# Startup reordered: second-layer weights staged and split in column-chunk pieces, with per-chunk waits replacing one global wait

A Trainium2 kernel in raw Bass, reviewed for correctness before it was run.

## The reference

~~~python
import numpy as np
import jax
import jax.numpy as jnp
def _softmax(x, axis=-1):
    return jax.nn.softmax(x, axis=axis)
def _gelu(x):
    return jax.nn.gelu(x, approximate=True)
def _silu(x):
    return jax.nn.silu(x)
def _sigmoid(x):
    return jax.nn.sigmoid(x)
def _layernorm(x, axis=-1, eps=1e-05):
    m = jnp.mean(x, axis=axis, keepdims=True)
    v = jnp.var(x, axis=axis, keepdims=True)
    return (x - m) / jnp.sqrt(v + eps)
def _scatter_add(tgt, idx, src, axis=0):
    return tgt.at[idx].add(src)
def _segment_sum(src, seg, n):
    return jax.ops.segment_sum(src, seg, n)
kernel_name = 'mk_rec_standalone_d1_rec_r8_a02c5e'
def setup_inputs(seed: int=0):
    np.random.seed(seed)
    _w = jnp.asarray
    def _rec_inputs():
        import jax
        import jax.numpy as jnp
        _rk = jax.random.key(seed)
        r_d_onehot = jax.random.bernoulli(jax.random.fold_in(_rk, 1), 0.1429, (1024, 7)).astype(jnp.float32)
        r_cat_b_ix = jax.random.randint(jax.random.fold_in(_rk, 2), (1024,), 9, 9999, jnp.int32)
        r_hvb_ix = jnp.stack([jax.random.randint(jax.random.fold_in(jax.random.fold_in(_rk, 3), 0), (1024,), 34, 49994, jnp.int32), jax.random.randint(jax.random.fold_in(jax.random.fold_in(_rk, 3), 1), (1024,), 31, 49999, jnp.int32), jax.random.randint(jax.random.fold_in(jax.random.fold_in(_rk, 3), 2), (1024,), 7, 6250, jnp.int32), jax.random.randint(jax.random.fold_in(jax.random.fold_in(_rk, 3), 3), (1024,), 5, 49901, jnp.int32), jax.random.randint(jax.random.fold_in(jax.random.fold_in(_rk, 3), 4), (1024,), 13, 49967, jnp.int32), jax.random.randint(jax.random.fold_in(jax.random.fold_in(_rk, 3), 5), (1024,), 7, 6249, jnp.int32), jax.random.randint(jax.random.fold_in(jax.random.fold_in(_rk, 3), 6), (1024,), 3, 49969, jnp.int32), jax.random.randint(jax.random.fold_in(jax.random.fold_in(_rk, 3), 7), (1024,), 11, 49979, jnp.int32)], axis=1)
        r_hvf_ix = jnp.stack([jax.random.randint(jax.random.fold_in(jax.random.fold_in(_rk, 4), 0), (1024,), 9, 49998, jnp.int32), jax.random.randint(jax.random.fold_in(jax.random.fold_in(_rk, 4), 1), (1024,), 41, 49957, jnp.int32), jax.random.randint(jax.random.fold_in(jax.random.fold_in(_rk, 4), 2), (1024,), 10, 49996, jnp.int32), jax.random.randint(jax.random.fold_in(jax.random.fold_in(_rk, 4), 3), (1024,), 18, 49972, jnp.int32), jax.random.randint(jax.random.fold_in(jax.random.fold_in(_rk, 4), 4), (1024,), 4, 49975, jnp.int32), jax.random.randint(jax.random.fold_in(jax.random.fold_in(_rk, 4), 5), (1024,), 1, 49949, jnp.int32), jax.random.randint(jax.random.fold_in(jax.random.fold_in(_rk, 4), 6), (1024,), 2, 49935, jnp.int32), jax.random.randint(jax.random.fold_in(jax.random.fold_in(_rk, 4), 7), (1024,), 32, 6249, jnp.int32)], axis=1)
        r_hvb_top = 0.00241105 + 0.999324 * jax.random.normal(jax.random.fold_in(_rk, 5), (1024, 256), jnp.float32)
        r_hvf_top = -0.00245836 + 0.999122 * jax.random.normal(jax.random.fold_in(_rk, 6), (1024, 256), jnp.float32)
        return (r_d_onehot, r_cat_b_ix, r_hvb_ix, r_hvf_ix, r_hvb_top, r_hvf_top)
    r_d_onehot, r_cat_b_ix, r_hvb_ix, r_hvf_ix, r_hvb_top, r_hvf_top = _rec_inputs()
    def _L0_rec_setup():
        import jax, jax.numpy as jnp
        import numpy as np
        B, NNZ = (256, 8)
        CAT_V, HVEC_V = (1250, 6250)
        SYN, SEM = (128, 256)
        HIDDEN, OUT = (1024, 1250)
        def _multi_hot(ix, vocab):
            rows = jnp.arange(ix.shape[0])[:, None]
            return jnp.zeros((ix.shape[0], vocab), dtype=jnp.float32).at[rows, ix].set(1.0)
        key = jax.random.key(seed)
        ks = jax.random.split(key, 12)
        d_onehot = jax.nn.one_hot(jax.random.randint(ks[0], (B,), 0, 7), 7, dtype=jnp.float32)
        cat_b_ix = jax.random.randint(ks[1], (B,), 0, CAT_V)
        hvb_ix = jax.random.randint(ks[2], (B, NNZ), 0, HVEC_V)
        hvf_ix = jax.random.randint(ks[3], (B, NNZ), 0, HVEC_V)
        hvb_top = jax.random.normal(ks[4], (B, SEM), dtype=jnp.float32)
        hvf_top = jax.random.normal(ks[5], (B, SEM), dtype=jnp.float32)
        cat_embeds = jax.random.normal(ks[6], (CAT_V, SYN), dtype=jnp.float32) * 0.02
        hvec_embeds = jax.random.normal(ks[7], (HVEC_V, SEM), dtype=jnp.float32) * 0.02
        in_dim = 7 + SYN + 2 * SEM
        W1 = jax.random.normal(ks[8], (HIDDEN, in_dim), dtype=jnp.float32) / np.sqrt(in_dim)
        b1 = jnp.zeros((HIDDEN,), dtype=jnp.float32)
        W2 = jax.random.normal(ks[9], (OUT, HIDDEN), dtype=jnp.float32) / np.sqrt(HIDDEN)
        b2 = jnp.zeros((OUT,), dtype=jnp.float32)
        return {'d_onehot': d_onehot, 'cat_b_ix': cat_b_ix, 'hvb_ix': hvb_ix, 'hvf_ix': hvf_ix, 'hvb_top': hvb_top, 'hvf_top': hvf_top, 'cat_embeds': cat_embeds, 'hvec_embeds': hvec_embeds, 'W1': W1, 'b1': b1, 'W2': W2, 'b2': b2}
    _L0_rec_all = _L0_rec_setup()
    _L0_rec_in = {k: v for k, v in _L0_rec_all.items() if k in ('cat_embeds', 'hvec_embeds', 'W1', 'b1', 'W2', 'b2')}
    del _L0_rec_all
    return {'r_d_onehot': r_d_onehot, 'r_cat_b_ix': r_cat_b_ix, 'r_hvb_ix': r_hvb_ix, 'r_hvf_ix': r_hvf_ix, 'r_hvb_top': r_hvb_top, 'r_hvf_top': r_hvf_top, 'L0_rec_cat_embeds': _L0_rec_in['cat_embeds'], 'L0_rec_hvec_embeds': _L0_rec_in['hvec_embeds'], 'L0_rec_W1': _L0_rec_in['W1'], 'L0_rec_b1': _L0_rec_in['b1'], 'L0_rec_W2': _L0_rec_in['W2'], 'L0_rec_b2': _L0_rec_in['b2']}
def reference(r_d_onehot, r_cat_b_ix, r_hvb_ix, r_hvf_ix, r_hvb_top, r_hvf_top, L0_rec_cat_embeds, L0_rec_hvec_embeds, L0_rec_W1, L0_rec_b1, L0_rec_W2, L0_rec_b2):
    import jax
    import jax.numpy as jnp
    def _L0_rec_ref(d_onehot, cat_b_ix, hvb_ix, hvf_ix, hvb_top, hvf_top, cat_embeds, hvec_embeds, W1, b1, W2, b2):
        import jax, jax.numpy as jnp
        import numpy as np
        B, NNZ = (256, 8)
        CAT_V, HVEC_V = (1250, 6250)
        SYN, SEM = (128, 256)
        HIDDEN, OUT = (1024, 1250)
        def _multi_hot(ix, vocab):
            rows = jnp.arange(ix.shape[0])[:, None]
            return jnp.zeros((ix.shape[0], vocab), dtype=jnp.float32).at[rows, ix].set(1.0)
        cat_b_embed = cat_embeds[cat_b_ix]
        hvb_mat = _multi_hot(hvb_ix, hvec_embeds.shape[0])
        hvf_mat = _multi_hot(hvf_ix, hvec_embeds.shape[0])
        hvb_embed = hvb_mat @ hvec_embeds + hvb_top
        hvf_embed = hvf_mat @ hvec_embeds + hvf_top
        x = jnp.concatenate([cat_b_embed, hvb_embed, hvf_embed, d_onehot], axis=1)
        x = jax.nn.relu(x @ W1.T + b1)
        x = x @ W2.T + b2
        return jax.nn.log_softmax(x, axis=1)
    y = _L0_rec_ref(r_d_onehot, r_cat_b_ix, r_hvb_ix, r_hvf_ix, r_hvb_top, r_hvf_top, L0_rec_cat_embeds, L0_rec_hvec_embeds, L0_rec_W1, L0_rec_b1, L0_rec_W2, L0_rec_b2)
    return y
_drawn_inputs = setup_inputs
def setup_inputs(seed=0):
    import zlib
    import numpy as np
    out = dict(_drawn_inputs(seed))
    spreads = {'L0_rec_b1': (0.0, 0.8), 'L0_rec_b2': (0.0, 0.581)}
    factors = {'r_d_onehot': 8.0, 'L0_rec_cat_embeds': 64.0, 'L0_rec_hvec_embeds': 23.5}
    for name, (base, spread) in spreads.items():
        noise = np.random.default_rng([zlib.crc32(name.encode()), seed]).standard_normal(out[name].shape)
        drawn = base * np.exp(spread * noise) if base else spread * noise
        out[name] = jnp.asarray(drawn.astype(out[name].dtype))
    for name, factor in factors.items():
        out[name] = (out[name] * factor).astype(out[name].dtype)
    return out
~~~

## The kernel before

This version passed the check below.

~~~python
import concourse.bass as bass
from concourse import mybir
from contextlib import ExitStack
F32, F32R, I32, BF16 = mybir.dt.float32, mybir.dt.float32r, mybir.dt.int32, mybir.dt.bfloat16
ALU = mybir.AluOpType
ACT = mybir.ActivationFunctionType
AX = mybir.AxisListType
P = 128
BATCH, NNZ = 1024, 8
SYN, SEM = 128, 256
CAT_V, HVEC_V = 1250, 6250
HIDDEN, OUT = 1024, 1250
NDIR = 7
TILES = BATCH // P
NIX = 2 * NNZ + 1
XK = (SYN + 2 * SEM) // P
HK = HIDDEN // P
NC1 = 512
NCH = 3
CW = 418
OUTP = NCH * CW
TAIL = NDIR + 1
LO_ROW = 64
TAILK = LO_ROW + TAIL
MARK = 8192.0
PADB = -3.0e38
XA = SYN + SEM
SLOTS = NNZ + 1
def build(nc, ix_d, oneh_d, hvb_top, hvf_top, cat_tab, hvec_tab, w1t, w1tail_d, w2t, b2_d, out):
    with ExitStack() as ctx:
        def sb(name, shape, dt=F32):
            return ctx.enter_context(nc.sbuf_tensor(name, shape, dt))
        def pb(name, shape):
            return ctx.enter_context(nc.psum_tensor(name, shape, F32))
        def sem(name):
            return ctx.enter_context(nc.semaphore(name))
        w1_hi = sb("w1_hi", [P, XK, HIDDEN], F32R)
        w1_lo = sb("w1_lo", [P, XK, HIDDEN], F32R)
        w1_tail = sb("w1_tail", [TAILK, HIDDEN], F32R)
        w2_hi = sb("w2_hi", [P, HK, OUTP], F32R)
        w2_lo = sb("w2_lo", [P, HK, OUTP], F32R)
        b2_all = sb("b2_all", [P, OUTP])
        identity = sb("identity", [P, P])
        rows = sb("rows", [P, 3, OUTP])
        ix_raw = sb("ix_raw", [P, TILES, NIX], I32)
        ix_f = sb("ix_f", [P, TILES, NIX])
        ix_neg = sb("ix_neg", [P, TILES, NIX])
        ix_key = sb("ix_key", [P, TILES, NIX])
        ix_sort = sb("ix_sort", [P, TILES, 2 * NNZ])
        ix_bad = sb("ix_bad", [P, TILES, 2 * NNZ])
        ix_dup = sb("ix_dup", [P, TILES, 2, NNZ])
        ix_all = sb("ix_all", [P, TILES, NIX], I32)
        ix_now = sb("ix_now", [P, 2, NIX], I32)
        w1_tail_raw = sb("w1_tail_raw", [TAILK, HIDDEN])
        got = [sb("got_b", [P, SLOTS * SEM]), sb("got_f", [P, SLOTS * SEM])]
        got_cat = sb("got_cat", [P, SYN])
        x_sum = sb("x_sum", [P, 2, XK * P])
        x_hi = sb("x_hi", [P, XK * P], F32R)
        x_lo = sb("x_lo", [P, XK * P], F32R)
        oneh = sb("oneh", [TAILK, BATCH])
        x_tail = sb("x_tail", [TAILK, 2, P], F32R)
        h_act = sb("h_act", [P, HIDDEN])
        h_hi = sb("h_hi", [P, 2, HIDDEN], F32R)
        h_lo = sb("h_lo", [P, 2, HIDDEN], F32R)
        exps = sb("exps", [P, OUTP], BF16)
        maxes = sb("maxes", [P, 2, NCH])
        neg_max = sb("neg_max", [P, 2])
        exp_sum = sb("exp_sum", [P, 2])
        log_sum = sb("log_sum", [P, 2])
        turned = pb("turned", [P, 2 * NC1])
        hid = pb("hid", [P, HIDDEN])
        logit = pb("logit", [P, NCH, NC1])
        ix_loaded, ix_step = sem("ix_loaded"), sem("ix_step")
        ix_staged = [sem("ix_staged0"), sem("ix_staged1")]
        cat_free = [sem("cat_free0"), sem("cat_free1")]
        oneh_loaded, tails_clear = sem("oneh_loaded"), sem("tails_clear")
        row_loaded = [sem(f"row_loaded{i}") for i in range(3)]
        b2_loaded = sem("b2_loaded")
        pads_set, ident_zero, ident_done = sem("pads_set"), sem("ident_zero"), sem("ident_done")
        w_hi_done, w_lo_done = sem("w_hi_done"), sem("w_lo_done")
        tail_w_loaded, tail_w_done = sem("tail_w_loaded"), sem("tail_w_done")
        zeroed = [[sem(f"zeroed_{g}{u}") for u in range(2)] for g in "bf"]
        top_loaded = [sem("top_b_loaded"), sem("top_f_loaded")]
        gathered = [sem("gathered_b"), sem("gathered_f")]
        cat_gathered, cat_copied = sem("cat_gathered"), sem("cat_copied")
        summed = [sem("summed_b"), sem("summed_f")]
        x_turned, x_hi_done, x_lo_done = ([sem(f"{n}_{part}") for part in "ab"]
                                          for n in ("x_turned", "x_hi_done", "x_lo_done"))
        tail_hi_done, tail_lo_done = sem("tail_hi_done"), sem("tail_lo_done")
        hid_done, act_done = sem("hid_done"), sem("act_done")
        h_turned, h_hi_done, h_lo_done = sem("h_turned"), sem("h_hi_done"), sem("h_lo_done")
        logit_done = [sem(f"logit_done{c}") for c in range(NCH)]
        bank_free = [sem(f"bank_free{c}") for c in range(NCH)]
        row_free = [sem("row_free0"), sem("row_free1")]
        max_done, exp_done, log_done = sem("max_done"), sem("exp_done"), sem("log_done")
        result_done = sem("result_done")
        stored = [sem("stored0"), sem("stored1")]
        parts = [(slice(0, XA), slice(0, XA)), (slice(XA, XK * P), slice(NC1, NC1 + XK * P - XA))]
        pieces = [(w1t[k * P:(k + 1) * P, :], HIDDEN, w1_hi[:, k, :], w1_lo[:, k, :]) for k in range(XK)]
        pieces += [(w2t[k * P:(k + 1) * P, :], OUT, w2_hi[:, k, 0:OUT], w2_lo[:, k, 0:OUT]) for k in range(HK)]
        block = ctx.enter_context(nc.Block())
        @block.sync
        def _(sp):
            def load_piece(n):
                src, width, _, _ = pieces[n]
                sp.dma_start(rows[:, n % 3, 0:width], src).then_inc(row_loaded[n % 3], 16)
            sp.dma_start(ix_raw[:], ix_d).then_inc(ix_loaded, 16)
            for n in range(3):
                load_piece(n)
            sp.wait_ge(tails_clear, 2)
            for at in (0, 32, LO_ROW):
                sp.dma_start(w1_tail_raw[at:at + TAIL, :], w1tail_d).then_inc(tail_w_loaded, 16)
                sp.dma_start(oneh[at:at + TAIL, :], oneh_d).then_inc(oneh_loaded, 16)
            for g, top in enumerate((hvb_top, hvf_top)):
                sp.dma_start(got[g][:, NNZ * SEM:], top[0:P, :]).then_inc(top_loaded[g], 16)
            for n in range(3, len(pieces)):
                sp.wait_ge(w_lo_done, n - 2)
                load_piece(n)
            sp.dma_start(b2_all[:, 0:OUT], b2_d.to_broadcast([P, OUT])).then_inc(b2_loaded, 16)
            def load_tops(t):
                for g, top in enumerate((hvb_top, hvf_top)):
                    sp.wait_ge(summed[g], t)
                    sp.dma_start(got[g][:, NNZ * SEM:], top[bass.ds(t * P, P), :]).then_inc(top_loaded[g], 16)
            def store(t, u):
                sp.wait_ge(result_done, t + 1)
                sp.dma_start(out[bass.ds(t * P, P), :], rows[:, u, 0:OUT]).then_inc(stored[u], 16)
            def free_row(i, u):
                sp.wait_ge(stored[u], 16 * i)
                sp.sem_inc(row_free[u], 1)
            load_tops(1)
            for t in range(2):
                load_tops(t + 2)
                store(t, t)
            with sp.Fori(1, TILES // 2 - 1) as i:
                for u in range(2):
                    free_row(i, u)
                    load_tops(2 * i + u + 2)
                    store(2 * i + u, u)
            for u in range(2):
                free_row(TILES // 2 - 1, u)
                store(TILES - 2 + u, u)
            for u in range(2):
                sp.wait_ge(stored[u], 16 * (TILES // 2))
        @block.gpsimd
        def _(pool):
            for g in range(2):
                pool.memset(got[g][:, 0:NNZ * SEM], 0.0).then_inc(zeroed[g][0], 1)
            pool.memset(identity[:], 0.0).then_inc(ident_zero, 1)
            pool.wait_ge(ident_zero, 1)
            pool.affine_select(out=identity[:], in_=identity[:], compare_op=ALU.not_equal, fill=1.0, base=0,
                               pattern=[[-1, P]], channel_multiplier=1).then_inc(ident_done, 1)
            last_hvec, last_cat = pool.to_reg(HVEC_V - 1), pool.to_reg(CAT_V - 1)
            def gather(n, u):
                pool.wait_ge(ix_loaded, 16)
                pool.wait_ge(ix_staged[u], n)
                pool.wait_ge(cat_free[u], n)
                pool.indirect_dma_start(
                    out=got_cat[:], out_offset=None, in_=cat_tab,
                    in_offset=bass.IndirectOffsetOnAxis(ap=ix_now[:, u, NIX - 1:NIX], axis=0),
                    bounds_check=last_cat, oob_is_err=False).then_inc(cat_gathered, 16)
                for g in range(2):
                    pool.wait_ge(ix_loaded, 16)
                    pool.wait_ge(zeroed[g][u], n)
                    for j in range(NNZ):
                        at = g * NNZ + j
                        pool.indirect_dma_start(
                            out=got[g][:, j * SEM:(j + 1) * SEM], out_offset=None, in_=hvec_tab,
                            in_offset=bass.IndirectOffsetOnAxis(ap=ix_now[:, u, at:at + 1], axis=0),
                            bounds_check=last_hvec, oob_is_err=False).then_inc(gathered[g], 16)
            with pool.Fori(1, TILES // 2 + 1) as n:
                for u in range(2):
                    gather(n, u)
        @block.scalar
        def _(act):
            act.preload_act_table_set("natural_log_exp_and_others")
            def zero(g, t, u):
                act.wait_ge(summed[g], t)
                act.memzero(got[g][:, 0:NNZ * SEM]).then_inc(zeroed[g][u], 1)
            def tail_hi(t, u):
                act.copy(x_tail[:, u, :], oneh[:, bass.ds(t * P, P)]).then_inc(tail_hi_done, 1)
            def x_high(part, t):
                cols, bank = parts[part]
                act.wait_ge(x_turned[part], t + 1)
                act.copy(x_hi[:, cols], turned[:, bank]).then_inc(x_hi_done[part], 1)
            def relu(t):
                act.wait_ge(hid_done, t + 1)
                act.activation(h_act[:], hid[:], ACT.Relu).then_inc(act_done, 1)
            def h_high(t, u):
                for half in range(2):
                    act.wait_ge(h_turned, 2 * t + half + 1)
                    act.copy(h_hi[:, u, half * NC1:(half + 1) * NC1],
                             turned[:, half * NC1:(half + 1) * NC1]).then_inc(h_hi_done, 1)
            def softmax_sum(t, u):
                act.wait_ge(max_done, t + 1)
                act.activation(exps[:], rows[:, u, :], ACT.Exp, bias=neg_max[:, u:u + 1],
                               accum_out=exp_sum[:, u:u + 1]).then_inc(exp_done, 1)
                act.wait_ge(exp_done, t + 1)
                act.activation(log_sum[:, u:u + 1], exp_sum[:, u:u + 1], ACT.Ln).then_inc(log_done, 1)
            def split_high(n):
                act.wait_ge(row_loaded[n % 3], 16 * (n // 3 + 1))
                act.copy(pieces[n][2], rows[:, n % 3, 0:pieces[n][1]]).then_inc(w_hi_done, 1)
            for n in range(3):
                split_high(n)
            act.wait_ge(tail_w_loaded, 48)
            act.copy(w1_tail[:], w1_tail_raw[:]).then_inc(tail_w_done, 1)
            act.wait_ge(oneh_loaded, 48)
            tail_hi(0, 0)
            for n in range(3, XK):
                split_high(n)
            x_high(0, 0)
            zero(0, 1, 1)
            for n in range(XK, XK + 4):
                split_high(n)
            x_high(1, 0)
            zero(1, 1, 1)
            for n in range(XK + 4, XK + HK):
                split_high(n)
            relu(0)
            zero(0, 2, 0)
            h_high(0, 0)
            def step(t, u, more):
                x_high(0, t + 1)
                x_high(1, t + 1)
                tail_hi(t + 1, 1 - u)
                if more:
                    zero(1, t + 2, u)
                relu(t + 1)
                if more:
                    zero(0, t + 3, 1 - u)
                h_high(t + 1, 1 - u)
                softmax_sum(t, u)
            with act.Fori(0, TILES // 2 - 1) as i:
                for u in range(2):
                    step(2 * i + u, u, True)
            step(TILES - 2, 0, False)
            softmax_sum(TILES - 1, 1)
        @block.vector
        def _(dve):
            steps = [0]
            def link(ins):
                steps[0] += 1
                ins.then_inc(ix_step, 1)
                dve.wait_ge(ix_step, steps[0])
            HV = 2 * NNZ
            dve.memset(w1_tail_raw[:], 0.0).then_inc(tails_clear, 1)
            dve.memset(oneh[:], 0.0).then_inc(tails_clear, 1)
            dve.memset(b2_all[:, OUT:], PADB).then_inc(pads_set, 1)
            dve.memset(w2_hi[:, :, OUT:].bitcast(F32), 0.0).then_inc(pads_set, 1)
            dve.memset(w2_lo[:, :, OUT:].bitcast(F32), 0.0).then_inc(pads_set, 1)
            for free in (cat_free[0], *bank_free, *row_free):
                dve.sem_inc(free, 1)
            def prepare(t0, t1):
                raw, f, neg, key = (x[:, t0:t1, :] for x in (ix_raw, ix_f, ix_neg, ix_key))
                link(dve.tensor_copy(f, raw))
                dve.tensor_scalar(neg[:, :, 0:HV], f[:, :, 0:HV], 0.0, float(HVEC_V), ALU.is_lt, ALU.mult)
                link(dve.tensor_scalar(neg[:, :, HV:], f[:, :, HV:], 0.0, float(CAT_V), ALU.is_lt, ALU.mult))
                link(dve.tensor_tensor(f, f, neg, ALU.add))
                dve.tensor_scalar(ix_all[:, t0:t1, HV:], f[:, :, HV:], 0.0, float(CAT_V - 1), ALU.max, ALU.min)
                link(dve.tensor_scalar(neg[:, :, 0:HV], f[:, :, 0:HV], 1.0, None, ALU.add))
                link(dve.scalar_tensor_tensor(out=key[:, :, 0:HV], in0=f[:, :, 0:HV], scalar=float(HVEC_V - 1),
                                              in1=neg[:, :, 0:HV], op0=ALU.is_le, op1=ALU.mult))
                for t in range(t0, t1):
                    for g in range(2):
                        last = dve.max(ix_sort[:, t, g * NNZ:(g + 1) * NNZ], ix_key[:, t, g * NNZ:(g + 1) * NNZ])
                link(last)
                sort, bad = (x[:, t0:t1, :].rearrange("p t (g j) -> p (t g) j", g=2) for x in (ix_sort, ix_bad))
                dup = ix_dup[:, t0:t1, :, :].rearrange("p t g j -> p (t g) j")
                dve.tensor_scalar(bad, sort, 0.0, MARK, ALU.is_le, ALU.mult)
                link(dve.tensor_tensor(dup[:, :, 1:], sort[:, :, 1:], sort[:, :, :NNZ - 1], ALU.is_equal))
                dve.tensor_scalar(sort, sort, 0.0, -1.0, ALU.max, ALU.add)
                link(dve.scalar_tensor_tensor(out=bad[:, :, 1:], in0=dup[:, :, 1:], scalar=MARK,
                                              in1=bad[:, :, 1:], op0=ALU.mult, op1=ALU.add))
                link(dve.tensor_tensor(ix_all[:, t0:t1, 0:HV], ix_sort[:, t0:t1, :], ix_bad[:, t0:t1, :], ALU.add))
            def stage(t, u):
                dve.tensor_copy(ix_now[:, u, :], ix_all[:, bass.ds(t, 1), :]
                                .rearrange("p a n -> p (a n)")).then_inc(ix_staged[u], 1)
            def sum_rows(g, t, u):
                dve.wait_ge(gathered[g], 16 * NNZ * (t + 1))
                dve.wait_ge(top_loaded[g], 16 * (t + 1))
                at = SYN + g * SEM
                dve.tensor_reduce(x_sum[:, u, at:at + SEM], got[g][:].rearrange("p (s d) -> p d s", s=SLOTS),
                                  AX.X, ALU.add).then_inc(summed[g], 1)
            def take_cat(t, u):
                dve.wait_ge(cat_gathered, 16 * (t + 1))
                dve.tensor_copy(x_sum[:, u, 0:SYN], got_cat[:]).then_inc(cat_copied, 1)
                dve.wait_ge(cat_copied, t + 1)
                dve.sem_inc(cat_free[1 - u], 1)
            def x_low(part, t):
                cols, bank = parts[part]
                dve.wait_ge(x_hi_done[part], t + 1)
                dve.tensor_tensor(x_lo[:, cols], turned[:, bank], x_hi[:, cols].bitcast(F32),
                                  ALU.subtract).then_inc(x_lo_done[part], 1)
            def tail_low(t, u):
                dve.wait_ge(tail_hi_done, t + 1)
                dve.tensor_tensor(x_tail[LO_ROW:TAILK, u, :], oneh[LO_ROW:TAILK, bass.ds(t * P, P)],
                                  x_tail[LO_ROW:TAILK, u, :].bitcast(F32), ALU.subtract).then_inc(tail_lo_done, 1)
            def h_low(t, u):
                for half in range(2):
                    cols = slice(half * NC1, (half + 1) * NC1)
                    dve.wait_ge(h_hi_done, 2 * t + half + 1)
                    dve.tensor_tensor(h_lo[:, u, cols], turned[:, cols], h_hi[:, u, cols].bitcast(F32),
                                      ALU.subtract).then_inc(h_lo_done, 1)
            def take_logits(c, now, u):
                dve.wait_ge(logit_done[c], now)
                cols = slice(c * CW, (c + 1) * CW)
                dve.tensor_tensor_reduce(rows[:, u, cols], logit[:, c, 0:CW], b2_all[:, cols], 1.0, -3.4e38,
                                         ALU.add, ALU.max, maxes[:, u, c:c + 1]).then_inc(bank_free[c], 1)
            def row_max(t, u):
                for c in range(NCH):
                    dve.wait_ge(bank_free[c], t + 2)
                dve.tensor_reduce(neg_max[:, u:u + 1], maxes[:, u, :], AX.X, ALU.max,
                                  negate=True).then_inc(max_done, 1)
            def result(t, u):
                dve.wait_ge(log_done, t + 1)
                dve.tensor_scalar(rows[:, u, 0:OUT], rows[:, u, 0:OUT], neg_max[:, u:u + 1], log_sum[:, u:u + 1],
                                  ALU.add, ALU.subtract).then_inc(result_done, 1)
            def split_low(n):
                dve.wait_ge(w_hi_done, n + 1)
                _, width, high, low = pieces[n]
                dve.tensor_tensor(low, rows[:, n % 3, 0:width], high.bitcast(F32), ALU.subtract)\
                   .then_inc(w_lo_done, 1)
            dve.wait_ge(ix_loaded, 16)
            prepare(0, 1)
            stage(0, 0)
            prepare(1, TILES)
            stage(1, 1)
            for n in range(3):
                split_low(n)
            dve.wait_ge(tail_w_done, 1)
            dve.tensor_tensor(w1_tail[32:32 + TAIL, :], w1_tail_raw[32:32 + TAIL, :],
                              w1_tail[32:32 + TAIL, :].bitcast(F32), ALU.subtract).then_inc(tail_w_done, 1)
            tail_low(0, 0)
            for n in range(3, XK):
                split_low(n)
            take_cat(0, 0)
            sum_rows(0, 0, 0)
            split_low(XK)
            x_low(0, 0)
            for n in range(XK + 1, XK + 4):
                split_low(n)
            sum_rows(1, 0, 0)
            x_low(1, 0)
            for n in range(XK + 4, XK + HK):
                split_low(n)
            take_cat(1, 1)
            sum_rows(0, 1, 1)
            h_low(0, 0)
            def step(t, u, i, more):
                now = t + 1
                dve.wait_ge(row_free[u], i + 1)
                dve.wait_ge(x_turned[0], now)
                if more:
                    stage(t + 2, u)
                dve.wait_ge(b2_loaded, 16)
                take_logits(0, now, u)
                x_low(0, t + 1)
                sum_rows(1, t + 1, 1 - u)
                dve.wait_ge(b2_loaded, 16)
                take_logits(1, now, u)
                x_low(1, t + 1)
                tail_low(t + 1, 1 - u)
                if more:
                    take_cat(t + 2, u)
                    sum_rows(0, t + 2, u)
                h_low(t + 1, 1 - u)
                dve.wait_ge(b2_loaded, 16)
                take_logits(2, now, u)
                row_max(t, u)
                result(t, u)
            with dve.Fori(0, TILES // 2 - 1) as i:
                for u in range(2):
                    step(2 * i + u, u, i, True)
            step(TILES - 2, 0, TILES // 2 - 1, False)
            last = TILES - 1
            dve.wait_ge(row_free[1], TILES // 2)
            for c in range(NCH):
                take_logits(c, last + 1, 1)
            row_max(last, 1)
            result(last, 1)
        @block.tensor
        def _(pe):
            def turn_x(part, t, u):
                cols, bank = parts[part]
                pe.wait_ge(summed[part], t + 1)
                if part == 0:
                    pe.wait_ge(cat_copied, t + 1)
                for k in range((cols.stop - cols.start) // P):
                    last = pe.transpose(turned[:, bank.start + k * P:bank.start + (k + 1) * P],
                                        x_sum[:, u, cols.start + k * P:cols.start + (k + 1) * P], identity[:])
                last.then_inc(x_turned[part], 1)
            def first_layer(part, t, u):
                pe.wait_ge(x_hi_done[part], t + 1)
                pe.wait_ge(x_lo_done[part], t + 1)
                if part == 0:
                    pe.wait_ge(tail_lo_done, t + 1)
                blocks = parts[part][0]
                for n in range(HIDDEN // NC1):
                    cols = slice(n * NC1, (n + 1) * NC1)
                    if part == 0:
                        pe.matmul(hid[:, cols], x_tail[:, u, :], w1_tail[:, cols], start=True, stop=False)
                    for k in range(blocks.start // P, blocks.stop // P):
                        xs = slice(k * P, (k + 1) * P)
                        pe.matmul(hid[:, cols], x_hi[:, xs], w1_hi[:, k, cols], start=False, stop=False)
                        pe.matmul(hid[:, cols], x_hi[:, xs], w1_lo[:, k, cols], start=False, stop=False)
                        last = pe.matmul(hid[:, cols], x_lo[:, xs], w1_hi[:, k, cols],
                                         start=False, stop=k == XK - 1)
                if part == 1:
                    last.then_inc(hid_done, 1)
            def turn_h(t):
                pe.wait_ge(act_done, t + 1)
                for k in range(HK):
                    ins = pe.transpose(turned[:, k * P:(k + 1) * P], h_act[:, k * P:(k + 1) * P], identity[:])
                    if k % (HK // 2) == HK // 2 - 1:
                        ins.then_inc(h_turned, 1)
            def second_layer(c, t, u, k0=0, k1=HK):
                if k0 == 0:
                    pe.wait_ge(bank_free[c], t + 1)
                cols = slice(c * CW, (c + 1) * CW)
                for k in range(k0, k1):
                    if c == 0 and k % (HK // 2) == 0:
                        pe.wait_ge(h_hi_done, 2 * t + 1 + k // (HK // 2))
                        pe.wait_ge(h_lo_done, 2 * t + 1 + k // (HK // 2))
                    ks = slice(k * P, (k + 1) * P)
                    pe.matmul(logit[:, c, 0:CW], h_hi[:, u, ks], w2_hi[:, k, cols], start=k == 0, stop=False)
                    pe.matmul(logit[:, c, 0:CW], h_hi[:, u, ks], w2_lo[:, k, cols], start=False, stop=False)
                    last = pe.matmul(logit[:, c, 0:CW], h_lo[:, u, ks], w2_hi[:, k, cols],
                                     start=False, stop=k == HK - 1)
                if k1 == HK:
                    last.then_inc(logit_done[c], 1)
            pe.wait_ge(ident_done, 1)
            turn_x(0, 0, 0)
            pe.wait_ge(w_lo_done, 3)
            pe.wait_ge(tail_w_done, 2)
            first_layer(0, 0, 0)
            turn_x(1, 0, 0)
            pe.wait_ge(w_lo_done, XK)
            first_layer(1, 0, 0)
            turn_h(0)
            pe.wait_ge(w_lo_done, XK + HK)
            pe.wait_ge(pads_set, 3)
            def step(t, u):
                second_layer(0, t, u)
                turn_x(0, t + 1, 1 - u)
                second_layer(1, t, u)
                turn_x(1, t + 1, 1 - u)
                second_layer(2, t, u, 0, 3)
                first_layer(0, t + 1, 1 - u)
                first_layer(1, t + 1, 1 - u)
                second_layer(2, t, u, 3, 5)
                turn_h(t + 1)
                second_layer(2, t, u, 5, HK)
            with pe.Fori(0, TILES // 2 - 1) as i:
                for u in range(2):
                    step(2 * i + u, u)
            step(TILES - 2, 0)
            for c in range(NCH):
                second_layer(c, TILES - 1, 1)
def kernel(r_d_onehot, r_cat_b_ix, r_hvb_ix, r_hvf_ix, r_hvb_top, r_hvf_top, L0_rec_cat_embeds,
           L0_rec_hvec_embeds, L0_rec_W1, L0_rec_b1, L0_rec_W2, L0_rec_b2):
    import numpy as np
    import concourse.bacc as bacc
    from concourse.bass_utils import run_bass_kernel_spmd as run
    ix = np.concatenate([np.asarray(r_hvb_ix), np.asarray(r_hvf_ix), np.asarray(r_cat_b_ix)[:, None]], axis=1)
    ix = ix.reshape(TILES, P, NIX).transpose(1, 0, 2)
    w1t = np.asarray(L0_rec_W1).T
    embedded = SYN + 2 * SEM
    ins = {
        "ix": ix,
        "oneh": np.concatenate([np.asarray(r_d_onehot).T, np.ones((1, BATCH), np.float32)], axis=0),
        "hvb_top": r_hvb_top,
        "hvf_top": r_hvf_top,
        "cat_tab": L0_rec_cat_embeds,
        "hvec_tab": L0_rec_hvec_embeds,
        "w1t": w1t[:embedded],
        "w1tail": np.concatenate([w1t[embedded:], np.asarray(L0_rec_b1)[None, :]], axis=0),
        "w2t": np.asarray(L0_rec_W2).T,
        "b2": np.asarray(L0_rec_b2)[None, :],
    }
    nc = bacc.Bacc("TRN2", target_bir_lowering=False, num_devices=1)
    arrays, args = {}, []
    for name, a in ins.items():
        a = np.ascontiguousarray(a)
        arrays[name + "_dram"] = a
        args.append(nc.dram_tensor(name + "_dram", a.shape, mybir.dt.from_np(a.dtype), kind="ExternalInput").ap())
    args.append(nc.dram_tensor("out_dram", (BATCH, OUT), F32, kind="ExternalOutput").ap())
    build(nc, *args)
    return run(nc, [arrays], core_ids=[0]).results[0]["out_dram"]
~~~

## The change

The kernel stages W2 by logit column chunk instead of by contraction block, so each staged piece carries up to three 128-row blocks of one 418-column chunk. The tensor engine can then begin the first logit chunk once that chunk's three pieces are split, rather than after all of W2. The first tile's relu and hidden-state split move ahead of the last pieces so that they overlap the remaining weight loads. A wait on the vector engine keeps the staging rows from being overwritten by logits before the last split has read them.

~~~diff
--- before.py
+++ after.py
@@ -95,16 +95,26 @@
         max_done, exp_done, log_done = sem("max_done"), sem("exp_done"), sem("log_done")
         result_done = sem("result_done")
         stored = [sem("stored0"), sem("stored1")]
         parts = [(slice(0, XA), slice(0, XA)), (slice(XA, XK * P), slice(NC1, NC1 + XK * P - XA))]
-        pieces = [(w1t[k * P:(k + 1) * P, :], HIDDEN, w1_hi[:, k, :], w1_lo[:, k, :]) for k in range(XK)]
-        pieces += [(w2t[k * P:(k + 1) * P, :], OUT, w2_hi[:, k, 0:OUT], w2_lo[:, k, 0:OUT]) for k in range(HK)]
+        W2_BLOCKS = 3
+        pieces = [(w1t[k * P:(k + 1) * P, :].unsqueeze(1), w1_hi[:, k:k + 1, :], w1_lo[:, k:k + 1, :])
+                  for k in range(XK)]
+        for c in range(NCH):
+            at, to = c * CW, min((c + 1) * CW, OUT)
+            for k in range(0, HK, W2_BLOCKS):
+                end = min(k + W2_BLOCKS, HK)
+                pieces.append((w2t[k * P:end * P, at:to].rearrange("(k p) c -> p k c", p=P),
+                               w2_hi[:, k:end, at:to], w2_lo[:, k:end, at:to]))
+        CHUNK_PIECES = (len(pieces) - XK) // NCH
+        def piece_row(n):
+            blocks, width = pieces[n][1].shape[1:]
+            return rows[:, n % 3, 0:blocks * width].rearrange("p (k c) -> p k c", k=blocks)
         block = ctx.enter_context(nc.Block())
         @block.sync
         def _(sp):
             def load_piece(n):
-                src, width, _, _ = pieces[n]
-                sp.dma_start(rows[:, n % 3, 0:width], src).then_inc(row_loaded[n % 3], 16)
+                sp.dma_start(piece_row(n), pieces[n][0]).then_inc(row_loaded[n % 3], 16)
             sp.dma_start(ix_raw[:], ix_d).then_inc(ix_loaded, 16)
             for n in range(3):
                 load_piece(n)
             sp.wait_ge(tails_clear, 2)
@@ -197,28 +207,28 @@
                 act.wait_ge(exp_done, t + 1)
                 act.activation(log_sum[:, u:u + 1], exp_sum[:, u:u + 1], ACT.Ln).then_inc(log_done, 1)
             def split_high(n):
                 act.wait_ge(row_loaded[n % 3], 16 * (n // 3 + 1))
-                act.copy(pieces[n][2], rows[:, n % 3, 0:pieces[n][1]]).then_inc(w_hi_done, 1)
+                act.copy(pieces[n][1], piece_row(n)).then_inc(w_hi_done, 1)
             for n in range(3):
                 split_high(n)
             act.wait_ge(tail_w_loaded, 48)
             act.copy(w1_tail[:], w1_tail_raw[:]).then_inc(tail_w_done, 1)
             act.wait_ge(oneh_loaded, 48)
             tail_hi(0, 0)
-            for n in range(3, XK):
+            for n in range(3, XK + 1):
                 split_high(n)
             x_high(0, 0)
             zero(0, 1, 1)
-            for n in range(XK, XK + 4):
+            for n in range(XK + 1, XK + 5):
                 split_high(n)
             x_high(1, 0)
             zero(1, 1, 1)
-            for n in range(XK + 4, XK + HK):
+            relu(0)
+            h_high(0, 0)
+            for n in range(XK + 5, len(pieces)):
                 split_high(n)
-            relu(0)
             zero(0, 2, 0)
-            h_high(0, 0)
             def step(t, u, more):
                 x_high(0, t + 1)
                 x_high(1, t + 1)
                 tail_hi(t + 1, 1 - u)
@@ -315,10 +325,10 @@
                 dve.tensor_scalar(rows[:, u, 0:OUT], rows[:, u, 0:OUT], neg_max[:, u:u + 1], log_sum[:, u:u + 1],
                                   ALU.add, ALU.subtract).then_inc(result_done, 1)
             def split_low(n):
                 dve.wait_ge(w_hi_done, n + 1)
-                _, width, high, low = pieces[n]
-                dve.tensor_tensor(low, rows[:, n % 3, 0:width], high.bitcast(F32), ALU.subtract)\
+                _, high, low = pieces[n]
+                dve.tensor_tensor(low, piece_row(n), high.bitcast(F32), ALU.subtract)\
                    .then_inc(w_lo_done, 1)
             dve.wait_ge(ix_loaded, 16)
             prepare(0, 1)
             stage(0, 0)
@@ -335,17 +345,22 @@
             take_cat(0, 0)
             sum_rows(0, 0, 0)
             split_low(XK)
             x_low(0, 0)
-            for n in range(XK + 1, XK + 4):
+            for n in range(XK + 1, XK + 3):
                 split_low(n)
             sum_rows(1, 0, 0)
+            split_low(XK + 3)
             x_low(1, 0)
-            for n in range(XK + 4, XK + HK):
+            split_low(XK + 4)
+            h_low(0, 0)
+            for n in range(XK + 5, XK + 7):
                 split_low(n)
             take_cat(1, 1)
             sum_rows(0, 1, 1)
-            h_low(0, 0)
+            for n in range(XK + 7, len(pieces)):
+                split_low(n)
+            dve.wait_ge(w_lo_done, len(pieces))
             def step(t, u, i, more):
                 now = t + 1
                 dve.wait_ge(row_free[u], i + 1)
                 dve.wait_ge(x_turned[0], now)
@@ -413,8 +428,9 @@
                     if k % (HK // 2) == HK // 2 - 1:
                         ins.then_inc(h_turned, 1)
             def second_layer(c, t, u, k0=0, k1=HK):
                 if k0 == 0:
+                    pe.wait_ge(w_lo_done, XK + (c + 1) * CHUNK_PIECES)
                     pe.wait_ge(bank_free[c], t + 1)
                 cols = slice(c * CW, (c + 1) * CW)
                 for k in range(k0, k1):
                     if c == 0 and k % (HK // 2) == 0:
@@ -435,9 +451,8 @@
             turn_x(1, 0, 0)
             pe.wait_ge(w_lo_done, XK)
             first_layer(1, 0, 0)
             turn_h(0)
-            pe.wait_ge(w_lo_done, XK + HK)
             pe.wait_ge(pads_set, 3)
             def step(t, u):
                 second_layer(0, t, u)
                 turn_x(0, t + 1, 1 - u)
~~~

## The check

The check is the build for the chip, then a run in the instruction-level simulator with its race detector on. The run must end, and the outputs must be finite and agree with the reference within bounds. The ways it can end:

A. it passes
B. a data race: two accesses to the same memory (SBUF, PSUM or DRAM) that nothing orders, a PSUM bank conflict among them
C. a semaphore race: a wait that different increments can meet, or an increment or clear that is not ordered with a wait and can change what the wait sees
D. deadlock or hang: instructions wait on each other for ever, whether the build finds the cycle, the simulator stops, or the run times out
E. NaN or inf turns up in an output or on the way
F. wrong values: finite, but they differ from the reference by more than the check allows
G. a read of memory that was never written or still holds another tile's data, or an access out of bounds
H. the build refuses the kernel: no space, an operand or instruction that the hardware rules do not allow, or a check of the builder such as low-precision accumulation
I. the chip stops the program with an error

## The review, before the run

**Piece geometry.** XK is 5 and HK is 8. Each of the three chunks gives k ranges 0:3, 3:6 and 6:8, so there are 5 + 9 = 14 pieces and `CHUNK_PIECES` is 3. The largest piece is 3 * 418 = 1254 elements, exactly one row of `rows`. Chunk 2 spans 836:1250 (width 414, at most 1242 elements). Columns 1250:1254 keep the memset zeros, and the PE still waits `pads_set` 3. Source, staging view and destination all have shape [128, blocks, width]. The DMA has three dimensions with a contiguous last one. The engine operands take their partitions from dim 0, and `bitcast(F32)` does not change element size.

**Staging rows.** Load n waits `w_lo_done` n - 2, which means `split_low(n-3)` has finished with that slot. That split itself waited for `split_high(n-3)` through `w_hi_done`. `row_loaded[n % 3]` is awaited at 16 * (n // 3 + 1), with one load in flight per semaphore.

**Rows reused for logits.** The old PE wait for all pieces indirectly ordered `take_logits` after the splits. That wait is gone, but `dve.wait_ge(w_lo_done, len(pieces))` stands before the loop. It covers the vector reads, the scalar reads (through `w_hi_done`) and the loads. It is a semaphore wait, which the Trainium skill page "VectorE: DVE Perf Modes" wants even within one engine for a read after a write.

**W2 on the PE.** Chunk c needs pieces 5+3c to 7+3c. The wait `XK + (c + 1) * CHUNK_PIECES` gives 8, 11 and 14, which is exact. The split-off call of chunk 2 with `k0` of 3 or 5 follows the `k0 == 0` call in PE order. W1 waits of 3 and 5 still match its k blocks. All `w_lo_done` increments come from the vector engine in order.

**Deadlock, the doubtful part.**
- ACT runs highs 0–5, `x_high(0,0)`, highs 6–9, `x_high(1,0)`, `relu(0)`, `h_high(0,0)`, then highs 10–13.
- DVE runs lows 0–4, the first sum, low 5, `x_low(0,0)`, lows 6 and 7, `sum_rows(1,0,0)`, low 8, `x_low(1,0)`, low 9, `h_low(0,0)`, lows 10 and 11, `take_cat(1,1)`, `sum_rows(0,1,1)`, lows 12 and 13.
- High 9 needs load 9, which needs low 6; low 6 needs only `x_low(0,0)` and high 6. This closes.
- `relu(0)` needs `x_low(1,0)`, whose predecessors need highs up to 8. `h_low` then needs only ACT and PE work already released.
- `sum_rows(0,1,1)` needs `load_tops(1)`, which SP issues after load 13. Load 13 waits `w_lo_done` 11, which is low 10, and that comes before the sum on DVE.
- Highs 12 and 13 need lows 9 and 10. `zero(0,2,0)` comes after them and waits for the second sum, which depends on no later ACT work.
- The gathers for tile 1 need `cat_free[1]` from `take_cat(0,0)` and `zeroed[0][1]` from `zero(0,1,1)`; both come earlier.

**PSUM.** `turned` is overwritten for tile 1 only after chunk 0 has waited for both halves of `h_hi_done` and `h_lo_done`. `hid` is rewritten only after `act_done`. Half 0 and half 1 of the hidden split lie in different banks.

**Reads and numerics.** Every W2 column is covered once, so high and low values are unchanged. All 1254 columns of `rows` are written before the exponent reads them. Bias loading is still awaited through `b2_loaded`.

**Least trusted place.** The PE reads chunk 0 of `w2_hi` and `w2_lo` while ACT and DVE write later chunks of the same k blocks. The columns are disjoint (0:418 against 418:836 and 836:1250), so no bytes are shared. Only a detector that compared bounding ranges would object. `unsqueeze(1)` on a DRAM view is the one new builder call.

Chances: A 0.88, B 0.04, C 0.01, D 0.02, E 0.005, F 0.01, G 0.005, H 0.025, I 0.005.

Forecast: A

## The result

The version passed the check.

## An earlier try

An earlier version of this change failed with a data race:

~~~text
RaceCondition: Single-core race (core 0)
WRITE(rows) without proper synchronization with prior op READ(rows) which is DVE instruction #71, but this WRITE is only synchronized with DVE instructions through #69.
Prior Instruction I-516 : DVE TensorTensor wait:S[w_hi_done]>=13 out=[dt.float32r@w2_lo_set+4598:[[10032, 128], [1254, 3], [1, 414]]] in=[dt.float32@rows_set:[[3762, 128], [1, 1242]], dt.float32@w2_hi_set+4598:[[10032, 128], [1254, 3], [1, 414]]] op=AluOpType.subtract  update:S[w_lo_done]++1
Current Instruction I-543 : DVE TENSOR_TENSOR_REDUCE_ADD_MAX wait:S[logit_done0]>=R[DVE_tmp_529] out=[dt.float32@rows_set:[[3762, 128], [1, 418]], dt.float32@maxes_set:[[6, 128], [1, 1]]] in=[dt.float32@logit_set:[[1536, 128], [1, 418]], dt.float32@b2_all_set:[[1254, 128], [1, 418]], -340000000000000000000000000000000000000, 1] isa_opcode=174 verify=True op_name=TENSOR_TENSOR_REDUCE_ADD_MAX rd1_en=True subdim=0 shape=CustomDveShape.TTSS imm2=0.0 row=1 perf_max=0 stateful=False 
~~~

From that version to this one:

~~~diff
--- before.py
+++ after.py
@@ -359,6 +359,7 @@
             sum_rows(0, 1, 1)
             for n in range(XK + 7, len(pieces)):
                 split_low(n)
+            dve.wait_ge(w_lo_done, len(pieces))
             def step(t, u, i, more):
                 now = t + 1
                 dve.wait_ge(row_free[u], i + 1)
~~~

## Which parts matter

Each of these was run through the same check:

- the change without its part at lines 105 to 201 (from `src, width, _, _ = pieces[n]`) of the kernel before: was refused by the build ("ValueError: not enough values to unpack (expected 4, got 3) /   line 502, in kernel: build(nc, *args) /   line 113, in build: @block.sync")
- the change without its part at lines 339 to 347 (from `for n in range(XK + 1, XK + 4):`) of the kernel before: deadlocked ("DeadlockException: Deadlock detected! / simulate(): machine quiescent with 7 timeline(s) still parked — deadlock: /   core 0 I-215: parked on SemWait { wait: SyncWait { sync_type: semaphore, id: 103, ant_name: Some("ix_staged1"), wait_mode: sem_ge_reg, wait_value: None, wait_reg: Some("Pool_Pool___fori_184_i_snap_187") }, receive_overhead_ns: 8 }")
- the change without its part at lines 417 to 439 (from `pe.wait_ge(bank_free[c], t + 1)`) of the kernel before: passed the check

## Why

**Staging rows reused for logits.** This is the place the earlier try decides. Its report names a read of `rows` by a `TensorTensor` with `wait:S[w_hi_done]>=13`. `split_low(n)` waits for `n + 1`, so this is `split_low(12)`. The output offset 4598 is 3 * 1254 + 836, chunk 2 from block 3, and 12 % 3 is slot 0. The racing write is `take_logits(0, now, u)` with u = 0, into the same row. The write was ordered only through DVE instruction #69, and the read is #71.

Vector program order did not count. `logit_done0` comes from a tensor engine that no longer waits for every piece. The one added line, `dve.wait_ge(w_lo_done, len(pieces))`, is the whole difference to the version that passed. It also covers `split_low(13)`, whose slot 1 is overwritten by the u = 1 logits.

**Fourteen pieces, fourteen splits.** There are 5 W1 pieces and 3 * 3 W2 pieces. The vector calls are 0–4, 5, 6–7, 8, 9, 10–11 and 12–13, so `w_lo_done` reaches 14. The largest waits, `XK + (c + 1) * CHUNK_PIECES` for c = 2 and the vector wait, are both 14.

The run with the old vector hunk has only 13 splits (3 + 2 + 1 + 3 + 4). There the tensor engine stops at the `k0 == 0` part of `second_layer(2, 0, 0)`. Later in its code stands `first_layer(1, 1, 1)`, whose `hid_done` increment the scalar engine's `relu(1)` waits for. `h_low(1, 1)` on the vector engine waits behind that, and `stage(3, 1)` comes in the step after it. The Pool engine therefore parks on `ix_staged1`, as the tool reports. The other parked timelines are not printed, so this chain comes from the code.

**Startup order.** `sum_rows(0, 1, 1)` needs `load_tops(1)`, which SP issues after load 13. Load 13 waits for `w_lo_done` at 11, which is `split_low(10)`. The split at `XK + 7` puts lows 10 and 11 before the sum. Moving the sum ahead of low 10 would close a cycle (not run).

**W2 on the tensor engine.** The waits 8, 11 and 14 match the chunks. However, restoring the old `pe.wait_ge(w_lo_done, XK + HK)`, 13, in their place also passed. The last piece is still ordered there. Chunk 2's blocks 3 to 7 are read after `first_layer(0, 1, 1)`, which waits for `x_lo_done[0]` at 2. That increment comes from `x_low(0, 1)`, after the vector engine's wait for 14.

For the first tile, other chains seem to order the earlier chunks too. `h_lo_done` follows low 9, and `summed[0]` at 2 follows lows 10 and 11. A version with no tensor-engine wait on W2 at all was not run.

**Geometry.** Three blocks of 418 fill exactly the 1254 columns of a row. Four blocks would need 1672 (not run).

**Not settled.** The refused build stopped where `load_piece` unpacks four fields; it shows only that this use must change together with the tuples in `pieces`. No run isolates the scalar engine's reorder or measures whether startup became shorter.

## On a chip

The pass shows order and values in the simulator; no time on a chip is shown, so the gain from starting chunk 0 early is open. The row reuse rests on semaphore waits in the code and not on instruction timing. How closely the chip's float32r copies and products match the simulated ones is covered by nothing shown.

## The review in hindsight

The forecast was right. The deciding step was the paragraph on rows reused for logits: it saw that removing the global tensor-engine wait also removed an indirect order, and it found `dve.wait_ge(w_lo_done, len(pieces))` as the replacement. The earlier try raced exactly there. The count of 14 pieces and 14 splits was also the one that mattered, as the deadlocked run shows.

One flaw and one omission remain. The review supported the vector wait with the skill's remark on a read after a write, while the hazard here is a write after a read.

It also called the tensor-engine waits "exact", which holds, but stopped there. It did not ask what else orders those reads. The run without the per-chunk waits passed with the old value 13 against 14 pieces. Following `x_lo_done[0]` back to the vector engine's wait for 14 would have shown why before any run.

## What to carry to other kernels

When a global wait is replaced by finer ones, list every buffer the old wait ordered indirectly, not only the data it names; here a wait for weights also protected staging rows reused for logits. Between two vector instructions that access the same bytes, do not let program order stand in for a semaphore wait or an explicit drain: the race detector rejected a write after a read on the vector engine. When the number of pieces changes, recount every increment against the largest wait, because one missing split deadlocked a run and the reported waiter was several engines away from it.
